# A change to a kernel

A Trainium2 kernel in raw Bass. Each change is traced through the code before it is run; then its result is given, and at the end why.

## The inputs

The reference program's inputs, by name, type and shape:

~~~text
dense_ctx: float32 [1024, 16]
ids: int32 [1024, 32]
tbl_0: float32 [1250, 64]
tbl_1: float32 [12500, 64]
tbl_2: float32 [12500, 64]
tbl_3: float32 [1250, 64]
tbl_4: float32 [125000, 64]
tbl_5: float32 [1250, 64]
tbl_6: float32 [1000, 64]
tbl_7: float32 [12500, 64]
tbl_8: float32 [12500, 64]
tbl_9: float32 [1250, 64]
tbl_10: float32 [12500, 64]
tbl_11: float32 [1250, 64]
tbl_12: float32 [125000, 64]
tbl_13: float32 [125000, 64]
tbl_14: float32 [1000, 64]
tbl_15: float32 [1000, 64]
tbl_16: float32 [12500, 64]
tbl_17: float32 [1000, 64]
tbl_18: float32 [12500, 64]
tbl_19: float32 [1000, 64]
tbl_20: float32 [12500, 64]
tbl_21: float32 [1000, 64]
tbl_22: float32 [1250, 64]
tbl_23: float32 [1000, 64]
tbl_24: float32 [1250, 64]
tbl_25: float32 [1250, 64]
tbl_26: float32 [1000, 64]
tbl_27: float32 [1000, 64]
tbl_28: float32 [1250, 64]
tbl_29: float32 [1000, 64]
tbl_30: float32 [1000, 64]
tbl_31: float32 [1000, 64]
W_top1: float32 [512, 512]
b_top1: float32 [512]
W_top2: float32 [512, 256]
b_top2: float32 [256]
W_top3: float32 [256, 1]
L0_rec_kernel: float32 [64, 496, 64]
~~~

## The kernel

This version passes the check below.

~~~python
import numpy as np
import concourse.bass as bass
from concourse import mybir
from contextlib import ExitStack
BATCH, FIELDS, EMBED, DENSE = 1024, 32, 64, 16
PAIRS = FIELDS * (FIELDS - 1) // 2
HID1, HID2 = 512, 256
P = 128
TILES = FIELDS // 2
SIZE = 256
BLOCKS = BATCH // SIZE
SUBS = SIZE // P
K_ORDER = []
for tile in range(TILES):
    K_ORDER += [((tile, s), (tile, s + 1)) for s in range(0, tile - 1, 2)]
    if tile % 4 == 3:
        K_ORDER.append(((tile - 2, tile - 3), (tile, tile - 1)))
    if tile % 8 == 7:
        K_ORDER.append((tile, None))
NK = len(K_ORDER)
WIDE = (8, 9, 10, 11)
IN_PASSES = [((tile, 0), (tile, 1)) for tile in range(2, TILES)] + [((tile, 2), (tile, 3)) for tile in WIDE]
DOUBLES = [double for double in K_ORDER if double not in IN_PASSES]
ND = len(DOUBLES)
QUADS = ND // 2
SLOTS = 16
ZGROUPS, ZROWS = 2, 4
PASSES = [(tile,) if tile in WIDE else (tile, tile + 1) for tile in range(2, TILES) if tile in WIDE or tile % 2 == 0]
NP = len(PASSES) * SUBS
SUMS = 16
SIDE_ROWS = 2 * (QUADS - SLOTS)
assert NK == 62 and ND == 44 and QUADS == 22 and NP == 18 and len(WIDE) == 4 and 2 * SIDE_ROWS + 8 == 32
def k_of(d):
    return K_ORDER.index(DOUBLES[d])
def self_tile(tile, bank, half, side):
    return tile - 7 + 4 * side + 2 * bank + half
def z_row(d, bank, half, side):
    q, first = divmod(d, 2)
    column_tile = 32 * (2 * first + bank)
    return (side, column_tile + 2 * q + half) if q < SLOTS else (2, column_tile + SIDE_ROWS * side + 2 * (q - SLOTS) + half)
def pass_row(tile, bank, field):
    return 8 * (tile - 2) + 4 * bank + field
def wide_row(tile, bank, field):
    return 32 * WIDE.index(tile) + 2 * SIDE_ROWS + 4 * bank + field - 4
WIDE_DONE = SUBS * (PASSES.index(WIDE[-1:]) + 1)
def tile_of(d):
    return DOUBLES[d][0] if DOUBLES[d][1] is None else DOUBLES[d][1][0]
def pass_of(j):
    return PASSES[j // SUBS], j % SUBS
URING, PRING, CRING, RING, LANES = 3, 8, 3, 5, 8
BURST = 4
RATE = (5, 7)
def quads_behind(n):
    return range(max(0, n // 2 - 3), n // 2 - 1) if n % BURST == BURST - 1 else range(0)
LOOKED_UP = BLOCKS * TILES
SMALL, CHUNKS = 1000, 8
PART = SMALL // CHUNKS
SPLIT = ((0, 112), (112, PART))
FIELD_AT = list(range(FIELDS))
for here, there in ((4, 14), (5, 15), (7, 17), (8, 19), (9, 21)):
    FIELD_AT[here], FIELD_AT[there] = there, here
FRONT = (2, 3, 0, 1, 4)
BY_PRODUCT = tuple(m for m, tile in enumerate(FRONT) if tile >= 2)
PRODUCTS, FIRST_SMALL = len(BY_PRODUCT), 4
def tile_at(m):
    b, tile = divmod(m, TILES)
    return b, FRONT[tile] if b == 0 and tile < len(FRONT) else tile
IN_Z_PS = BY_PRODUCT[1:]
def copied_first(m):
    return max([n + 1 for n in range(m) if (n in IN_Z_PS) == (m in IN_Z_PS)], default=0) if m < len(FRONT) else m
def rows_needed(b, tile):
    return b * TILES + max(FRONT.index(t) if b == 0 and t in FRONT else t for t in range(tile + 1)) + 1
def lane_count(m):
    return 32 * SUBS * (m // LANES + (m % LANES not in BY_PRODUCT))
IN_TURN = [m for m in range(LOOKED_UP) if tile_at(m)[1] >= 4 and m not in BY_PRODUCT]
def tiles_in_front(m):
    place = IN_TURN.index(m) if m in IN_TURN else 0
    return max(0, m - LANES + 1, IN_TURN[place - RING] + 1 if place >= RING else 0)
AHEAD = 30
def pieces_in_front(m):
    return max(0, (4 * m - AHEAD) * (ND + NP) // (4 * TILES))
K_FIRST = [min(d for d, double in enumerate(K_ORDER) if (double[1] or double)[0] == tile) for tile in range(2, TILES)] + [NK]
K_AFTER_TILE = [max(0, tile - 3) for tile in range(2, TILES)]
START, GATHER, LANDING = 3.2, 1.25, 2.35
PIECE, QUAD, TURN, TRANSPOSE, COPY, FOLD, FILL, PRODUCT, COMPARE = 0.87, 0.87, 0.17, 0.33, 0.55, 0.5, 0.23, 3.5, 4.8
class Plan:
    def __init__(self):
        self.order, self.before, self.behind, self.quads, self.sums, self.folded = [], [], [], [], [], []
        self.fill = [0] * LOOKED_UP
        self.now, self.copied, self.issued, self.there, self.done, self.here = 5.6, 0, START, [], [], []
        self.open, self.passes, self.summed, self.folds, self.doubles, self.through, self.marks = [], 0, [], 0, 0, [0], [(0, 0, 0)]
        while self.doubles < BLOCKS * ND:
            self.step()
        while self.open:
            self.add_sums(SUMS, 0)
    def landed(self, m):
        while len(self.there) <= m:
            n = len(self.there)
            if n in BY_PRODUCT:
                self.there.append(6.0 + COMPARE * (tile_at(n)[1] - 1) - PRODUCT)
                continue
            self.issued = max(self.issued, self.done[tiles_in_front(n) - 1] if tiles_in_front(n) else 0, self.through[pieces_in_front(n)]) + 2 * SUBS * GATHER
            self.there.append(self.issued - GATHER + LANDING)
        return self.there[m]
    def count(self):
        m = len(self.done)
        return 2 if m >= TILES and m % 2 == 0 else 1
    def next_there(self):
        return self.landed(len(self.done) + self.count() - 1)
    def left(self):
        n = self.doubles
        while n < BLOCKS * ND and rows_needed(n // ND, tile_of(n % ND)) <= len(self.done):
            n += 1
        return n - self.doubles
    def pass_there(self):
        b, j = divmod(self.passes, NP)
        return b < BLOCKS and len(self.open) < CRING and rows_needed(b, pass_of(j)[0][-1]) <= len(self.done)
    def transpose(self, into):
        m, count = len(self.done), self.count()
        if self.next_there() > self.now:
            if m < len(FRONT) and m not in BY_PRODUCT:
                self.fill[m] = int(0.8 * (self.next_there() - self.now) / FILL)
            self.now = self.next_there()
        into.append((m, count))
        if m in BY_PRODUCT:
            self.now = max(self.now + PRODUCT, 6.0 + COMPARE * (tile_at(m)[1] - 1))
        else:
            self.now += TURN + TRANSPOSE * count
        self.done += [self.now] * count
        self.copied = self.now + COPY
    def step(self):
        left, more = self.left(), len(self.done) < LOOKED_UP
        if more and (left == 0 or left == 1 and len(self.done) < TILES):
            if self.next_there() > self.now and self.pass_there():
                self.add_pass()
                return
            self.transpose(self.here)
            if left == 0:
                if self.left() and self.pass_there():
                    self.add_pass()
                if len(self.done) < TILES or not self.left():
                    return
        self.add_double()
    def append(self, what):
        self.order.append(what)
        self.before.append(self.here)
        self.here = []
        self.behind.append([])
        self.quads.append(range(0))
        self.sums.append([])
        self.folded.append(None)
        self.now += PIECE
        self.through.append(self.now + PIECE)
        self.mark()
        self.add_sums(RATE[len(self.open) == CRING or self.doubles >= (BLOCKS - 1) * ND], 2)
    def mark(self, quads=0):
        self.marks.append((self.now, len(self.order), quads or self.marks[-1][2]))
    def in_front(self, m, part):
        first, last = (next(mark[0] for mark in self.marks if mark[1] == n * (ND + NP)) for n in (1, BLOCKS))
        due = first + (last - first) / (4 * (LOOKED_UP - TILES)) * (4 * (m - TILES) - AHEAD + part)
        return max(mark for mark in self.marks if mark[0] <= max(0, due))
    def add_double(self):
        n = self.doubles
        b, d = divmod(n, ND)
        if self.left() and rows_needed(b, tile_of(d)) == len(self.done):
            self.now = max(self.now, self.copied)
        self.append((b, d, None))
        self.doubles += 1
        if n % BURST == BURST - 1:
            if self.pass_there():
                self.add_pass()
            if self.pass_there() and len(self.open) < 2:
                self.add_pass()
            if len(self.done) < LOOKED_UP and self.next_there() <= self.now - 1.5:
                self.transpose(self.behind[-1])
            self.quads[-1] = quads_behind(n)
            self.now += TURN
            for quad in self.quads[-1]:
                self.now += QUAD
                self.mark(quad + 1)
            self.now += TURN
            if self.summed and len(self.order) > self.summed[0] + 3:
                self.summed.pop(0)
                self.folded[-1] = self.folds
                self.folds += 1
                self.now += FOLD
    def add_pass(self):
        b, j = divmod(self.passes, NP)
        self.append((b, None, j))
        self.open.append([len(self.order) - 1, b, j, 0])
        self.passes += 1
    def add_sums(self, count, distance):
        while count > 0 and self.open and self.open[0][0] <= len(self.order) - 1 - distance:
            n, b, j, first = self.open[0]
            end = min(SUMS, first + count)
            count -= end - first
            self.sums[-1].append((b, j, first, end))
            self.open[0][3] = end
            if end == SUMS:
                self.open.pop(0)
                if j == NP - 1:
                    self.summed.append(len(self.order))
PLAN = Plan()
AT = {what: n for n, what in enumerate(PLAN.order)}
PIECES = len(PLAN.order)
SELFS = [(b, d) for b, d, _ in PLAN.order if d is not None and DOUBLES[d][1] is None]
BACK_AT = next(n for n in range(PIECES) if PLAN.quads[n])
assert PIECES == len(AT) == BLOCKS * (ND + NP) and PLAN.folds == BLOCKS
def tower(nc, ids, first_ids, tables, kern, dense, w1, b1, w2, b2, w3, out):
    f32, f32r, u32 = mybir.dt.float32, mybir.dt.float32r, mybir.dt.uint32
    ALU, ACT = mybir.AluOpType, mybir.ActivationFunctionType
    with ExitStack() as ctx:
        def sb(name, shape, dt=f32):
            return ctx.enter_context(nc.sbuf_tensor(name, shape, dt))
        def pb(name, shape):
            return ctx.enter_context(nc.psum_tensor(name, shape, f32))
        def sem(name):
            return ctx.enter_context(nc.semaphore(name))
        k_sb = sb("k_sb", [P, NK, 2, P])
        rows = sb("rows", [P, TILES, BATCH])
        nat = sb("nat", [P, RING, SUBS, P])
        nat03 = sb("nat03", [P, 2, SUBS, 4, P])
        prod = sb("prod", [P, PRING, 2, 2, SIZE])
        with nc.sbuf_tensor("id_row", [1, 2 * SIZE * PRODUCTS], f32r) as id_row, nc.sbuf_tensor("one_row", [1, PART], f32r) as one_row:
            pass
        pass_prod = sb("pass_prod", [P, CRING, 2, 2, SIZE])
        z_nat = sb("z_nat", [P, 2, SUBS, P])
        z_wide = sb("z_wide", [P, SUBS, P])
        zT = sb("zT", [P, ZROWS, BATCH])
        by_self = sb("by_self", [P, 2, 2, SIZE])
        w3_sb = sb("w3_sb", [P, HID2 // P])
        b1_sb = sb("b1_sb", [P, HID1 // P])
        b2_sb = sb("b2_sb", [P, HID2 // P])
        ids_sb = sb("ids_sb", [P, BATCH // P * FIELDS], u32)
        ident = sb("ident", [P, P])
        sel = sb("sel", [P, 62])
        w1_sb, w2_sb = rows[:, :, 0:P], rows[:, 0:HID1 * HID2 // P // P, P:2 * P]
        def cols_of(b):
            return slice(b * SIZE, (b + 1) * SIZE)
        k_flat = k_sb.rearrange("p d s n -> p (d s n)")
        small = [rows[0:PART, n, 2 * SIZE:] for n in range(4)]
        ones = [rows[0:PART, 4 + n, 2 * SIZE:] for n in range(12)] + [zT[0:PART, n, 2 * SIZE:] for n in range(4)]
        for t in range(2, PRODUCTS):
            spare = k_flat[0:PART, (NK - 20 * (t - 1)) * 2 * P:(NK - 20 * (t - 2)) * 2 * P].rearrange("p (x n) -> p x n", n=2 * SIZE)
            small += [spare[:, CHUNKS + h] for h in range(2)]
            ones += [spare[:, c] for c in range(CHUNKS)]
        small = [table.rearrange("p (c n) -> p c n", c=CHUNKS) for table in small]
        one_line = prod.rearrange("p r b s n -> p (r b s n)")[0:1]
        y_sb, row_number = prod[:, PRING - 1, 1, 1], nat03[:, 1, SUBS - 1, 3, 0:CHUNKS]
        small_ids = one_line[:, 0:2 * SIZE * PRODUCTS].bitcast(u32)
        id_numbers = prod.rearrange("p r b s n -> p (r b s n)")[0:PART, 20 * SIZE:20 * SIZE + 2 * SIZE * PRODUCTS].rearrange("p (t n) -> p t n", t=PRODUCTS)
        one_line = one_line[:, 8 * SIZE:8 * SIZE + PART]
        def h1T(g, cols):
            return k_flat[:, g * BATCH + cols.start:g * BATCH + cols.stop]
        def h2T(g, cols):
            return k_flat[:, (4 + g) * BATCH + cols.start:(4 + g) * BATCH + cols.stop]
        u_ps = pb("u_ps", [P, URING, 2, 2, SIZE])
        t_ps = pb("t_ps", [P, 2, SUBS, P])
        z_ps = pb("z_ps", [P, 2, SIZE])
        id_ps = [u_ps[0:PART, URING - 1, n].rearrange("p h n -> p (h n)") for n in range(2)]
        u_flat = u_ps.rearrange("p r h s n -> p (r h) (s n)")
        def h_ps(n):
            return u_flat[:, n % 6, :]
        ids_in, ident_zero, ident_ready = sem("ids_in"), sem("ident_zero"), sem("ident_ready")
        row_number_ready, ones_ready = sem("row_number_ready"), sem("ones_ready")
        small_ids_in, small_table_in = sem("small_ids_in"), [sem(f"small_table_in{t}") for t in range(PRODUCTS)]
        one_line_ready, one_row_ready, ids_copied, id_row_ready, ids_spread = sem("one_line_ready"), sem("one_row_ready"), sem("ids_copied"), sem("id_row_ready"), sem("ids_spread")
        sel_zero, sel_ready = sem("sel_zero"), sem("sel_ready")
        gathered = [sem(f"gathered{s}") for s in range(LANES)]
        transposed, rows_ready, by_self_in = sem("transposed"), sem("rows_ready"), sem("by_self_in")
        k_in = [sem(f"k_in{n}") for n in range(TILES)]
        u_ready, prod_ready, summed, z_out = sem("u_ready"), sem("prod_ready"), sem("summed"), sem("z_out")
        turned_back, nat_ready, wide_zero = sem("turned_back"), sem("nat_ready"), sem("wide_zero")
        z_zero, pass_summed, z_transposed, zT_out = sem("z_zero"), sem("pass_summed"), sem("z_transposed"), sem("zT_out")
        dense_in = [sem(f"dense_in{b}") for b in range(BLOCKS)]
        w1_in, w2_in, small_in = sem("w1_in"), sem("w2_in"), sem("small_in")
        h1_ps_ready, h1_ready, h2_ps_ready, h2_ready = sem("h1_ps_ready"), sem("h1_ready"), sem("h2_ps_ready"), sem("h2_ready")
        y_ps_ready, y_ready, stored = sem("y_ps_ready"), sem("y_ready"), sem("stored")
        def nat_of(m, s):
            b, tile = tile_at(m)
            return nat03[:, b % 2, s, tile, :] if tile < 4 else nat[:, IN_TURN.index(m) % RING, s, :]
        block_done = [max(AT[b, ND - 1, None], AT[b, None, NP - 1]) + 1 for b in range(BLOCKS)]
        block = ctx.enter_context(nc.Block())
        @block.gpsimd
        def _(pool):
            nc.gpsimd.memset(ident[:], 0.0).then_inc(ident_zero, 1)
            pool.wait_ge(ident_zero, 1)
            nc.gpsimd.affine_select(out=ident[:], in_=ident[:], compare_op=ALU.not_equal, fill=1.0, base=0,
                                    pattern=[[-1, P]], channel_multiplier=1).then_inc(ident_ready, 1)
            nc.gpsimd.iota(row_number[:], [[1, CHUNKS]], base=0, channel_multiplier=CHUNKS,
                           allow_small_or_imprecise_dtypes=True).then_inc(row_number_ready, 1)
            pool.wait_ge(ids_in, 16)
            for m in range(LOOKED_UP):
                if m in BY_PRODUCT:
                    continue
                b, tile = tile_at(m)
                if tiles_in_front(m):
                    pool.wait_ge(transposed, tiles_in_front(m))
                if tile == 0 and b >= 2:
                    pool.wait_ge(prod_ready, AT[b - 2, None, NP - 1] + 1)
                for n in range(SUBS):
                    for h in range(2):
                        _, pieces, quads = PLAN.in_front(m, 2 * n + h)
                        if pieces:
                            pool.wait_ge(u_ready, pieces)
                        if quads:
                            pool.wait_ge(summed, quads)
                        f = 2 * tile + h
                        col = (b * SUBS + n) * FIELDS + f
                        pool.indirect_dma_start(
                            nat_of(m, n)[:, h * EMBED:(h + 1) * EMBED], None, tables[f],
                            bass.IndirectOffsetOnAxis(ids_sb[:, col:col + 1], 0)).then_inc(gathered[m % LANES], 16)
            for m in range(LOOKED_UP - LANES, LOOKED_UP):
                pool.wait_ge(gathered[m % LANES], lane_count(m))
        @block.sync
        def _(sp):
            sp.dma_start(ids_sb[:], ids).then_inc(ids_in, 16)
            sp.dma_start(small_ids, first_ids).then_inc(small_ids_in, 16)
            def small_load(t):
                for h in range(2):
                    table = tables[FIRST_SMALL + 2 * t + h].rearrange("(p c) n -> p c n", c=CHUNKS)
                    for first, end in SPLIT:
                        sp.dma_start(small[2 * t + h][first:end], table[first:end]).then_inc(small_table_in[t], 16)
            for t in range(PRODUCTS):
                small_load(t)
            def by_self_load(n):
                b, d = SELFS[n]
                tile = DOUBLES[d][0]
                sp.wait_ge(rows_ready, b * TILES + tile + 1)
                if n > 0:
                    sp.wait_ge(prod_ready, AT[SELFS[n - 1] + (None,)] + 1)
                for bank in range(2):
                    for half in range(2):
                        t = self_tile(tile, bank, half, 0)
                        sp.dma_start(by_self[EMBED * half:EMBED * (half + 1), :, bank, :],
                                     rows[EMBED * (1 - bank):EMBED * (2 - bank), t:t + 5:4, cols_of(b)]).then_inc(by_self_in, 16)
            def dense_load(b):
                sp.dma_start(z_nat[:, b % 2, :, P - DENSE:P], dense[:, b * SUBS:(b + 1) * SUBS, :]).then_inc(dense_in[b], 16)
            for n, (first, end) in enumerate(zip(K_FIRST, K_FIRST[1:])):
                if K_AFTER_TILE[n] == 8:
                    by_self_load(0)
                if n == 0:
                    sp.wait_ge(gathered[FRONT.index(0)], lane_count(FRONT.index(0)))
                if K_AFTER_TILE[n]:
                    sp.wait_ge(transposed, K_AFTER_TILE[n])
                sp.dma_start(k_sb[:, first:end], kern[:, first:end]).then_inc(k_in[n + 2], 16)
            sp.dma_start(w3_sb[:], w3).then_inc(small_in, 16)
            sp.dma_start(b1_sb[:], b1).then_inc(small_in, 16)
            sp.dma_start(b2_sb[:], b2).then_inc(small_in, 16)
            sp.wait_ge(z_zero, 1)
            dense_load(0)
            dense_load(1)
            by_self_load(1)
            sp.wait_ge(prod_ready, block_done[0])
            sp.dma_start(w1_sb, w1).then_inc(w1_in, 16)
            sp.dma_start(w2_sb, w2).then_inc(w2_in, 16)
            for b in range(1, BLOCKS):
                by_self_load(2 * b)
                if b + 1 < BLOCKS:
                    sp.wait_ge(z_transposed, b)
                    dense_load(b + 1)
                by_self_load(2 * b + 1)
            sp.wait_ge(y_ready, 1)
            sp.dma_start(out.rearrange("o (k n) -> (o k) n", k=4), y_sb[0:P:32, :]).then_inc(stored, 16)
            sp.wait_ge(stored, 16)
        @block.scalar
        def _(act):
            def rows_out(m, count):
                b, tile = tile_at(m)
                act.wait_ge(transposed, m + count)
                if m in IN_Z_PS:
                    nc.scalar.activation(rows[:, tile, cols_of(b)], z_ps[:, 0], ACT.Copy).then_inc(rows_ready, 1)
                else:
                    nc.scalar.activation(rows[:, tile:tile + count, cols_of(b)],
                                         t_ps[:, 0:count].rearrange("p t n c -> p t (n c)"), ACT.Copy).then_inc(rows_ready, count)
            def add_along(b, j, first, end):
                tiles, s = pass_of(j)
                if first == 0:
                    act.wait_ge(prod_ready, AT[b, None, j] + 1)
                    if b > 0 and tiles == WIDE[0:1] and s == 0:
                        act.wait_ge(summed, b * QUADS)
                for x in range(first, end):
                    bank, t, field = x // 8, x // 4 % 2, x % 4
                    of = pass_prod[:, (b * NP + j) % CRING, bank, t, field * EMBED:(field + 1) * EMBED]
                    if tiles[0] in WIDE and t == 1:
                        row = wide_row(tiles[0], bank, 4 + field)
                        to = z_wide[:, s, row:row + 1]
                    else:
                        row = pass_row(tiles[0] if tiles[0] in WIDE else tiles[t], bank, field)
                        to = z_nat[:, b % 2, s, row:row + 1]
                    op = nc.scalar.activation(of, of, ACT.Copy, accum_out=to)
                if end == SUMS:
                    op.then_inc(pass_summed, 1)
            def z_evacuate(b, g):
                act.wait_ge(summed, b * QUADS + min(QUADS, (g + 1) * SLOTS))
                if g == 0:
                    nc.scalar.activation(zT[:, 0:2, cols_of(b)], z_ps[:], ACT.Copy).then_inc(z_out, 1)
                else:
                    nc.scalar.activation(zT[:, 2, cols_of(b)], z_ps[:, 0, :], ACT.Copy).then_inc(z_out, 1)
            def zT_evacuate(b):
                act.wait_ge(z_transposed, b + 1)
                nc.scalar.activation(zT[:, ZROWS - 1, cols_of(b)], t_ps[:, 0].rearrange("p n c -> p (n c)"), ACT.Copy).then_inc(zT_out, 1)
            act.wait_ge(ident_ready, 1)
            nc.scalar.activation(y_sb[:, 0:1], ident[:, 0:1], ACT.Copy)
            for t in range(PRODUCTS):
                act.wait_ge(ids_spread, t + 1)
                nc.scalar.activation(id_numbers[:, t], id_ps[t % 2], ACT.Copy).then_inc(ids_copied, 1)
            for n, (b, d, j) in enumerate(PLAN.order):
                for m, count in PLAN.before[n]:
                    if m == len(FRONT):
                        act.wait_ge(z_zero, 1)
                        act.wait_ge(wide_zero, 1)
                    rows_out(m, count)
                for which in PLAN.sums[n]:
                    add_along(*which)
                for m, count in PLAN.behind[n]:
                    rows_out(m, count)
                if n == BACK_AT:
                    act.wait_ge(turned_back, 1)
                    nc.scalar.activation(nat03[:, 0, :, 2:4, :].rearrange("p s t c -> p t s c"), t_ps[:], ACT.Copy).then_inc(nat_ready, 1)
                for q in PLAN.quads[n]:
                    if q % QUADS in (SLOTS - 1, QUADS - 1):
                        z_evacuate(q // QUADS, q % QUADS // SLOTS)
                if PLAN.folded[n] is not None:
                    zT_evacuate(PLAN.folded[n])
            z_evacuate(BLOCKS - 1, ZGROUPS - 1)
            act.wait_ge(small_in, 48)
            def h1_out(n):
                m, cols = n % 4, slice(n // 4 * 512, (n // 4 + 1) * 512)
                act.wait_ge(h1_ps_ready, n + 1)
                nc.scalar.activation(h1T(m, cols), h_ps(n), ACT.Relu, bias=b1_sb[:, m:m + 1]).then_inc(h1_ready, 1)
            for n in range(8):
                h1_out(n)
            for n in range(4):
                m, cols = n % 2, slice(n // 2 * 512, (n // 2 + 1) * 512)
                act.wait_ge(h2_ps_ready, n + 1)
                nc.scalar.activation(h2T(m, cols), h_ps(8 + n), ACT.Relu, bias=b2_sb[:, m:m + 1]).then_inc(h2_ready, 1)
            act.wait_ge(y_ps_ready, 1)
            nc.scalar.activation(y_sb[0:97, :], h_ps(12)[0:97, 0:(BATCH // 4)], ACT.Copy).then_inc(y_ready, 1)
        @block.vector
        def _(dve):
            nc.vector.memset(one_line, 1.0).then_inc(one_line_ready, 1)
            nc.vector.memset(sel[:], 0.0).then_inc(sel_zero, 1)
            nc.vector.memset(z_nat[:], 0.0).then_inc(z_zero, 1)
            nc.vector.memset(z_wide[:], 0.0).then_inc(wide_zero, 1)
            dve.wait_ge(one_line_ready, 1)
            nc.vector.tensor_copy(one_row[:], one_line).then_inc(one_row_ready, 1)
            dve.wait_ge(sel_zero, 1)
            nc.vector.memset(sel[0:EMBED, 30:31], 1.0).then_inc(sel_ready, 1)
            nc.vector.memset(sel[EMBED:P, 31:32], 1.0).then_inc(sel_ready, 1)
            dve.wait_ge(small_ids_in, 16)
            for t in range(PRODUCTS):
                part = slice(2 * SIZE * t, 2 * SIZE * (t + 1))
                nc.vector.tensor_copy(id_row[:, part], small_ids[:, part]).then_inc(id_row_ready, 1)
            dve.wait_ge(row_number_ready, 1)
            for n in range(PRODUCTS * CHUNKS):
                t, c = divmod(n, CHUNKS)
                dve.wait_ge(ids_copied, t + 1)
                for h in range(2):
                    half = slice(SIZE * h, SIZE * (h + 1))
                    nc.vector.tensor_scalar(ones[n][:, half], id_numbers[:, t, half], row_number[0:PART, c:c + 1], None, ALU.is_equal).then_inc(ones_ready, 1)
            def multiply_double(n, b, d):
                u, a = u_ps[:, n % URING], b * ND + d
                to = prod[:, a % PRING]
                dve.wait_ge(u_ready, n + 1)
                if a >= PRING:
                    dve.wait_ge(summed, (a - PRING) // 2 + 1)
                one, two = DOUBLES[d]
                if two is not None:
                    by = rows[:, one[1]:two[1] + 1:two[1] - one[1], cols_of(b)]
                    nc.vector.tensor_tensor(to, u, by.unsqueeze(1).to_broadcast([P, 2, 2, SIZE]), ALU.mult).then_inc(prod_ready, 1)
                else:
                    dve.wait_ge(by_self_in, 64 * (SELFS.index((b, d)) + 1))
                    nc.vector.tensor_tensor(to, u, by_self.rearrange("p s b n -> p b s n"), ALU.mult).then_inc(prod_ready, 1)
            def multiply_pass(n, b, j):
                u, k = u_ps[:, n % URING], b * NP + j
                dve.wait_ge(u_ready, n + 1)
                if k >= CRING:
                    dve.wait_ge(pass_summed, k - CRING + 1)
                tiles, s = pass_of(j)
                if tiles[0] in WIDE:
                    if b == 0:
                        dve.wait_ge(nat_ready, 1)
                    by = nat03[:, b % 2, s].rearrange("p (x t) n -> p x (t n)", x=2).unsqueeze(1)
                else:
                    by = nat03[:, b % 2, s, 0:2].rearrange("p t n -> p (t n)").unsqueeze(1).unsqueeze(1)
                nc.vector.tensor_tensor(pass_prod[:, k % CRING], u, by.to_broadcast([P, 2, 2, SIZE]), ALU.mult).then_inc(prod_ready, 1)
            for n, (b, d, j) in enumerate(PLAN.order):
                if d is not None:
                    multiply_double(n, b, d)
                else:
                    multiply_pass(n, b, j)
        @block.tensor
        def _(pe):
            def fill(n, count):
                if count and n >= URING:
                    pe.wait_ge(prod_ready, n - URING + 1)
                for _ in range(count):
                    nc.tensor.matmul(u_ps[:, n % URING, 0, 0, 0:P], ident[:], ident[:], start=True, stop=True)
            def transpose(m, count, folds, turned):
                for t in range(m, m + count):
                    pe.wait_ge(gathered[t % LANES], lane_count(t))
                pe.wait_ge(rows_ready, copied_first(m))
                if folds:
                    pe.wait_ge(zT_out, folds)
                if turned:
                    pe.wait_ge(nat_ready, 1)
                for t in range(count):
                    for s in range(SUBS):
                        op = nc.tensor.transpose(t_ps[:, t, s, :], nat_of(m + t, s), ident[:])
                op.then_inc(transposed, count)
            def turn_back(tiles):
                pe.wait_ge(rows_ready, tiles)
                for t in range(2):
                    for s in range(SUBS):
                        op = nc.tensor.transpose(t_ps[:, t, s, :], rows[:, 2 + t, s * P:(s + 1) * P], ident[:])
                op.then_inc(turned_back, 1)
            def spread_ids(t):
                pe.wait_ge(id_row_ready, t + 1)
                if t >= 2:
                    pe.wait_ge(ids_copied, t - 1)
                nc.tensor.matmul(id_ps[t % 2], one_row[:], id_row[:, 2 * SIZE * t:2 * SIZE * (t + 1)], start=True, stop=True).then_inc(ids_spread, 1)
            def look_up(m):
                t = tile_at(m)[1] - 2
                place = z_ps[:, 0] if m in IN_Z_PS else t_ps[:, 0].rearrange("p s n -> p (s n)")
                pe.wait_ge(small_table_in[t], 16 * len(SPLIT) * 2)
                if copied_first(m):
                    pe.wait_ge(rows_ready, copied_first(m))
                for c in range(CHUNKS):
                    for h in range(2):
                        pe.wait_ge(ones_ready, 2 * (t * CHUNKS + c) + h + 1)
                        op = nc.tensor.matmul(place[EMBED * h:EMBED * (h + 1)], small[2 * t + h][:, c],
                                              ones[t * CHUNKS + c][:, SIZE * h:SIZE * (h + 1)], start=c == 0, stop=c == CHUNKS - 1)
                op.then_inc(transposed, 1)
            def fold(b, tiles):
                pe.wait_ge(pass_summed, (b + 1) * NP)
                pe.wait_ge(dense_in[b], 16)
                pe.wait_ge(rows_ready, tiles)
                if b > 0:
                    pe.wait_ge(zT_out, b)
                for s in range(SUBS):
                    op = nc.tensor.transpose(t_ps[:, 0, s, :], z_nat[:, b % 2, s, :], ident[:])
                op.then_inc(z_transposed, 1)
            def interact(n, b, d):
                if n >= URING:
                    pe.wait_ge(prod_ready, n - URING + 1)
                pe.wait_ge(rows_ready, rows_needed(b, tile_of(d)))
                for side in range(2):
                    u = u_ps[:, n % URING, :, side, :]
                    if DOUBLES[d][1] is not None:
                        tile = DOUBLES[d][side][0]
                        for h in range(2):
                            part = slice(EMBED * h, EMBED * (h + 1))
                            op = nc.tensor.matmul(u[:, h, :], k_sb[part, k_of(d), side, :], rows[part, tile, cols_of(b)], start=True, stop=True)
                    else:
                        for turn in range(2):
                            for h in range(2):
                                half = turn ^ h
                                tile = self_tile(DOUBLES[d][0], h, half, side)
                                part, into = slice(EMBED * h, EMBED * (h + 1)), slice(EMBED * half, EMBED * (half + 1))
                                op = nc.tensor.matmul(u[into, h, :], k_sb[part, k_of(d), side, into],
                                                      rows[part, tile, cols_of(b)], start=True, stop=True)
                op.then_inc(u_ready, 1)
            def interact_pass(n, b, j):
                tiles, s = pass_of(j)
                at = b * SIZE + s * P
                if n >= URING:
                    pe.wait_ge(prod_ready, n - URING + 1)
                pe.wait_ge(rows_ready, rows_needed(b, tiles[-1]))
                for t, tile in enumerate(tiles):
                    k = K_ORDER.index(((tile, 0), (tile, 1)))
                    for h in range(2):
                        part = slice(EMBED * h, EMBED * (h + 1))
                        if tile in WIDE:
                            op = nc.tensor.matmul(u_ps[:, n % URING, h].rearrange("p x n -> p (x n)"), rows[part, tile, at:at + P],
                                                  k_sb[part, k:k + 2].rearrange("p d s n -> p (d s n)"), start=True, stop=True)
                        else:
                            op = nc.tensor.matmul(u_ps[:, n % URING, h, t, :], rows[part, tile, at:at + P],
                                                  k_sb[part, k].rearrange("p s n -> p (s n)"), start=True, stop=True)
                op.then_inc(u_ready, 1)
            def add_up(quad):
                b, q = divmod(quad, QUADS)
                g, slot = divmod(q, SLOTS)
                if slot == 0 and (b, g) != (0, 0):
                    pe.wait_ge(z_out, b * ZGROUPS + g)
                pe.wait_ge(prod_ready, AT[b, 2 * q + 1, None] + 1)
                a, last = 2 * quad, slot == SLOTS - 1 or q == QUADS - 1
                if g == 0:
                    for k in range(4):
                        op = nc.tensor.matmul(z_ps[32 * k:32 * k + 32, :, :], sel[:, 30 - 2 * slot:62 - 2 * slot],
                                              prod[:, (a + k // 2) % PRING, k % 2], start=slot == 0, stop=last)
                else:
                    for side in range(2):
                        row = SIDE_ROWS * side + 2 * slot
                        for k in range(4):
                            op = nc.tensor.matmul(z_ps[32 * k:32 * k + 32, 0, :], sel[:, 30 - row:62 - row],
                                                  prod[:, (a + k // 2) % PRING, k % 2, side], start=slot == side == 0, stop=False)
                    if last:
                        pe.wait_ge(pass_summed, b * NP + WIDE_DONE)
                        for s in range(SUBS):
                            for k in range(4):
                                op = nc.tensor.matmul(z_ps[32 * k:32 * k + 32, 0, s * P:(s + 1) * P], z_wide[:, s, 32 * k:32 * k + 32], ident[:],
                                                      start=False, stop=s == SUBS - 1)
                op.then_inc(summed, 1)
            pe.wait_ge(ident_ready, 1)
            pe.wait_ge(one_row_ready, 1)
            fill(0, 4)
            for t in range(PRODUCTS):
                spread_ids(t)
            pe.wait_ge(sel_ready, 2)
            k_here, tiles, folds = 1, 0, 0
            for n, (b, d, j) in enumerate(PLAN.order):
                for m, count in PLAN.before[n]:
                    fill(n, PLAN.fill[m])
                    if m in BY_PRODUCT:
                        look_up(m)
                    else:
                        transpose(m, count, folds, n > BACK_AT)
                    tiles += count
                needed = tile_of(d) if d is not None else pass_of(j)[0][-1]
                while k_here < needed:
                    k_here += 1
                    pe.wait_ge(k_in[k_here], 16)
                if d is not None:
                    interact(n, b, d)
                else:
                    interact_pass(n, b, j)
                for m, count in PLAN.behind[n]:
                    transpose(m, count, folds, n > BACK_AT)
                    tiles += count
                if n == BACK_AT:
                    turn_back(tiles)
                for quad in PLAN.quads[n]:
                    add_up(quad)
                if PLAN.folded[n] is not None:
                    fold(PLAN.folded[n], tiles)
                    folds += 1
            for quad in range(BLOCKS * QUADS - BURST // 2, BLOCKS * QUADS):
                add_up(quad)
            def h1_product(n):
                m, cols = n % 4, slice(n // 4 * 512, (n // 4 + 1) * 512)
                for r in range(ZROWS):
                    op = nc.tensor.matmul(h_ps(n), w1_sb[:, r * (HID1 // P) + m, :], zT[:, r, cols], start=r == 0, stop=r == ZROWS - 1)
                op.then_inc(h1_ps_ready, 1)
            pe.wait_ge(w1_in, 16)
            pe.wait_ge(z_out, (BLOCKS - 2) * ZGROUPS)
            pe.wait_ge(zT_out, BLOCKS - 2)
            pe.wait_ge(prod_ready, PIECES)
            for n in range(4):
                h1_product(n)
            pe.wait_ge(z_out, BLOCKS * ZGROUPS)
            pe.wait_ge(zT_out, BLOCKS)
            for n in range(4, 8):
                if n >= 6:
                    pe.wait_ge(h1_ready, n - 5)
                h1_product(n)
            pe.wait_ge(w2_in, 16)
            for n in range(4):
                m, cols = n % 2, slice(n // 2 * 512, (n // 2 + 1) * 512)
                pe.wait_ge(h1_ready, max(4 * (n // 2 + 1), n + 3))
                for g in range(HID1 // P):
                    op = nc.tensor.matmul(h_ps(8 + n), w2_sb[:, g * (HID2 // P) + m, :], h1T(g, cols), start=g == 0, stop=g == HID1 // P - 1)
                op.then_inc(h2_ps_ready, 1)
            pe.wait_ge(small_in, 48)
            for g in range(HID2 // P):
                for k in range(4):
                    if k % 2 == 0:
                        pe.wait_ge(h2_ready, k + g + 1)
                    op = nc.tensor.matmul(h_ps(12)[32 * k:32 * k + 1, 0:(BATCH // 4)], w3_sb[:, g:g + 1], h2T(g, slice(k * (BATCH // 4), (k + 1) * (BATCH // 4))),
                                          start=g == 0, stop=g == HID2 // P - 1)
            op.then_inc(y_ps_ready, 1)
def kernel(**inputs):
    import concourse.bacc as bacc
    from concourse.bass_utils import run_bass_kernel_spmd
    nc = bacc.Bacc("TRN2", target_bir_lowering=False, num_devices=1)
    arrays = {}
    def dram(name, a):
        a = np.ascontiguousarray(a)
        arrays[name] = a
        return nc.dram_tensor(name, a.shape, mybir.dt.from_np(a.dtype), kind="ExternalInput").ap()
    k_in = np.asarray(inputs["L0_rec_kernel"])
    w1_in = np.asarray(inputs["W_top1"])
    first = [r * (2 * FIELDS - r - 1) // 2 - r - 1 for r in range(FIELDS)]
    k_rows = np.zeros((2, EMBED, NK, 2, 2, EMBED), k_in.dtype)
    w1_rows = np.zeros((ZROWS, P, HID1), w1_in.dtype)
    for k, double in enumerate(K_ORDER):
        for side in range(2):
            for bank in range(2):
                for half in range(2):
                    if double[1] is not None:
                        tile, s = double[side]
                        moves, other = FIELD_AT[2 * tile + bank], FIELD_AT[2 * s + half]
                    else:
                        t = self_tile(double[0], bank, half, side)
                        moves, other = FIELD_AT[2 * t + bank], FIELD_AT[2 * t + 1 - bank]
                    pair = first[min(moves, other)] + max(moves, other)
                    k_rows[bank, :, k, side, half] = k_in[:, pair] if moves > other else k_in[:, pair].T
                    if double in DOUBLES:
                        w1_rows[z_row(DOUBLES.index(double), bank, half, side)] = w1_in[pair]
                    elif s >= 2:
                        w1_rows[2, wide_row(tile, bank, 2 * s + half)] = w1_in[pair]
                    else:
                        w1_rows[ZROWS - 1, pass_row(tile, bank, 2 * s + half)] = w1_in[pair]
    w1_rows[ZROWS - 1, P - DENSE:P] = w1_in[PAIRS:]
    ids = np.asarray(inputs["ids"])[:, FIELD_AT]
    first_ids = ids[0:SIZE, FIRST_SMALL:FIRST_SMALL + 2 * PRODUCTS].T.reshape(1, -1).view(np.uint32)
    ids = ids.reshape(BATCH // P, P, FIELDS).transpose(1, 0, 2).reshape(P, -1).view(np.uint32)
    args = [dram("ids", ids), dram("first_ids", first_ids), [dram(f"tbl_{f}", np.asarray(inputs[f"tbl_{f}"])) for f in FIELD_AT],
            dram("kern", k_rows.reshape(P, NK, 2, P)), dram("dense", np.asarray(inputs["dense_ctx"]).reshape(BATCH // P, P, DENSE).transpose(1, 0, 2)),
            dram("w1", w1_rows.transpose(1, 0, 2).reshape(P, -1, P)), dram("b1", np.asarray(inputs["b_top1"]).reshape(-1, P).T),
            dram("w2", np.asarray(inputs["W_top2"]).reshape(-1, P, HID2).transpose(1, 0, 2).reshape(P, -1, P)),
            dram("b2", np.asarray(inputs["b_top2"]).reshape(-1, P).T),
            dram("w3", np.asarray(inputs["W_top3"]).reshape(-1, P).T)]
    out = nc.dram_tensor("out", (1, BATCH), mybir.dt.float32, kind="ExternalOutput").ap()
    tower(nc, *args, out)
    r = run_bass_kernel_spmd(nc, [arrays], core_ids=[0])
    return r.results[0]["out"].reshape(BATCH, 1)
~~~

## The check

Each version is built for the chip and then run in the instruction-level simulator with its race detector on. The run must end, and the outputs must be finite and agree with the reference within bounds. A version can fail by a data race, a semaphore race, a deadlock, NaN or inf, wrong values, a read of memory that it has not written, or a refusal by the build. The simulator fills memory that was never written with NaN and refuses most reads of bytes that still belong to an earlier tile.

## Change 1, to the kernel above

~~~diff
--- before.py
+++ after.py
@@ -18,7 +18,7 @@
     if tile % 8 == 7:
         K_ORDER.append((tile, None))
 NK = len(K_ORDER)
-WIDE = (8, 9, 10, 11)
+WIDE = (6, 7, 8, 9, 10, 11, 12, 13)
 IN_PASSES = [((tile, 0), (tile, 1)) for tile in range(2, TILES)] + [((tile, 2), (tile, 3)) for tile in WIDE]
 DOUBLES = [double for double in K_ORDER if double not in IN_PASSES]
 ND = len(DOUBLES)
@@ -29,7 +29,7 @@
 NP = len(PASSES) * SUBS
 SUMS = 16
 SIDE_ROWS = 2 * (QUADS - SLOTS)
-assert NK == 62 and ND == 44 and QUADS == 22 and NP == 18 and len(WIDE) == 4 and 2 * SIDE_ROWS + 8 == 32
+assert NK == 62 and ND == 40 and QUADS == 20 and NP == 22 and len(WIDE) == 8 and 2 * SIDE_ROWS + 16 == 32
 def k_of(d):
     return K_ORDER.index(DOUBLES[d])
 def self_tile(tile, bank, half, side):
@@ -39,14 +39,19 @@
     column_tile = 32 * (2 * first + bank)
     return (side, column_tile + 2 * q + half) if q < SLOTS else (2, column_tile + SIDE_ROWS * side + 2 * (q - SLOTS) + half)
 def pass_row(tile, bank, field):
-    return 8 * (tile - 2) + 4 * bank + field
+    return 16 * (tile // 2 - 1) + 8 * bank + 4 * (tile % 2) + field
 def wide_row(tile, bank, field):
-    return 32 * WIDE.index(tile) + 2 * SIDE_ROWS + 4 * bank + field - 4
-WIDE_DONE = SUBS * (PASSES.index(WIDE[-1:]) + 1)
+    column_tile, half = divmod(WIDE.index(tile), 2)
+    return 32 * column_tile + 2 * SIDE_ROWS + 8 * half + 4 * bank + field - 4
+NW = len(WIDE) * SUBS
 def tile_of(d):
     return DOUBLES[d][0] if DOUBLES[d][1] is None else DOUBLES[d][1][0]
 def pass_of(j):
     return PASSES[j // SUBS], j % SUBS
+def by_scalar(j):
+    return pass_of(j)[0][0] in WIDE
+def wide_passes(k):
+    return k // NP * NW + sum(by_scalar(j) for j in range(k % NP))
 URING, PRING, CRING, RING, LANES = 3, 8, 3, 5, 8
 BURST = 4
 RATE = (5, 7)
@@ -93,6 +98,9 @@
             self.step()
         while self.open:
             self.add_sums(SUMS, 0)
+        if self.folds < BLOCKS:
+            self.folded[-1] = self.folds
+            self.folds += 1
     def landed(self, m):
         while len(self.there) <= m:
             n = len(self.there)
@@ -187,7 +195,10 @@
     def add_pass(self):
         b, j = divmod(self.passes, NP)
         self.append((b, None, j))
-        self.open.append([len(self.order) - 1, b, j, 0])
+        if by_scalar(j):
+            self.open.append([len(self.order) - 1, b, j, 0])
+        elif j == NP - 1:
+            self.summed.append(len(self.order))
         self.passes += 1
     def add_sums(self, count, distance):
         while count > 0 and self.open and self.open[0][0] <= len(self.order) - 1 - distance:
@@ -198,8 +209,6 @@
             self.open[0][3] = end
             if end == SUMS:
                 self.open.pop(0)
-                if j == NP - 1:
-                    self.summed.append(len(self.order))
 PLAN = Plan()
 AT = {what: n for n, what in enumerate(PLAN.order)}
 PIECES = len(PLAN.order)
@@ -270,7 +279,7 @@
         transposed, rows_ready, by_self_in = sem("transposed"), sem("rows_ready"), sem("by_self_in")
         k_in = [sem(f"k_in{n}") for n in range(TILES)]
         u_ready, prod_ready, summed, z_out = sem("u_ready"), sem("prod_ready"), sem("summed"), sem("z_out")
-        turned_back, nat_ready, wide_zero = sem("turned_back"), sem("nat_ready"), sem("wide_zero")
+        turned_back, nat_ready, wide_zero, pass_reduced = sem("turned_back"), sem("nat_ready"), sem("wide_zero"), sem("pass_reduced")
         z_zero, pass_summed, z_transposed, zT_out = sem("z_zero"), sem("pass_summed"), sem("z_transposed"), sem("zT_out")
         dense_in = [sem(f"dense_in{b}") for b in range(BLOCKS)]
         w1_in, w2_in, small_in = sem("w1_in"), sem("w2_in"), sem("small_in")
@@ -382,11 +391,11 @@
                 for x in range(first, end):
                     bank, t, field = x // 8, x // 4 % 2, x % 4
                     of = pass_prod[:, (b * NP + j) % CRING, bank, t, field * EMBED:(field + 1) * EMBED]
-                    if tiles[0] in WIDE and t == 1:
+                    if t == 1:
                         row = wide_row(tiles[0], bank, 4 + field)
                         to = z_wide[:, s, row:row + 1]
                     else:
-                        row = pass_row(tiles[0] if tiles[0] in WIDE else tiles[t], bank, field)
+                        row = pass_row(tiles[0], bank, field)
                         to = z_nat[:, b % 2, s, row:row + 1]
                     op = nc.scalar.activation(of, of, ACT.Copy, accum_out=to)
                 if end == SUMS:
@@ -475,8 +484,8 @@
             def multiply_pass(n, b, j):
                 u, k = u_ps[:, n % URING], b * NP + j
                 dve.wait_ge(u_ready, n + 1)
-                if k >= CRING:
-                    dve.wait_ge(pass_summed, k - CRING + 1)
+                if k >= CRING and by_scalar((k - CRING) % NP):
+                    dve.wait_ge(pass_summed, wide_passes(k - CRING + 1))
                 tiles, s = pass_of(j)
                 if tiles[0] in WIDE:
                     if b == 0:
@@ -485,6 +494,13 @@
                 else:
                     by = nat03[:, b % 2, s, 0:2].rearrange("p t n -> p (t n)").unsqueeze(1).unsqueeze(1)
                 nc.vector.tensor_tensor(pass_prod[:, k % CRING], u, by.to_broadcast([P, 2, 2, SIZE]), ALU.mult).then_inc(prod_ready, 1)
+                if not by_scalar(j):
+                    row = pass_row(tiles[0], 0, 0)
+                    if b >= 2:
+                        dve.wait_ge(z_transposed, b - 1)
+                    dve.wait_ge(prod_ready, n + 1)
+                    nc.vector.tensor_reduce(z_nat[:, b % 2, s, row:row + SUMS], pass_prod[:, k % CRING].rearrange("p h t (f n) -> p (h t f) n", f=4),
+                                            mybir.AxisListType.X, ALU.add).then_inc(pass_reduced, 1)
             for n, (b, d, j) in enumerate(PLAN.order):
                 if d is not None:
                     multiply_double(n, b, d)
@@ -533,7 +549,8 @@
                                               ones[t * CHUNKS + c][:, SIZE * h:SIZE * (h + 1)], start=c == 0, stop=c == CHUNKS - 1)
                 op.then_inc(transposed, 1)
             def fold(b, tiles):
-                pe.wait_ge(pass_summed, (b + 1) * NP)
+                pe.wait_ge(pass_summed, (b + 1) * NW)
+                pe.wait_ge(pass_reduced, (b + 1) * (NP - NW))
                 pe.wait_ge(dense_in[b], 16)
                 pe.wait_ge(rows_ready, tiles)
                 if b > 0:
@@ -596,7 +613,7 @@
                             op = nc.tensor.matmul(z_ps[32 * k:32 * k + 32, 0, :], sel[:, 30 - row:62 - row],
                                                   prod[:, (a + k // 2) % PRING, k % 2, side], start=slot == side == 0, stop=False)
                     if last:
-                        pe.wait_ge(pass_summed, b * NP + WIDE_DONE)
+                        pe.wait_ge(pass_summed, (b + 1) * NW)
                         for s in range(SUBS):
                             for k in range(4):
                                 op = nc.tensor.matmul(z_ps[32 * k:32 * k + 32, 0, s * P:(s + 1) * P], z_wide[:, s, 32 * k:32 * k + 32], ident[:],
~~~

### Trace

1. The hunks, in order:
   - `WIDE` grows from four tiles to eight (6 to 13). This alters `IN_PASSES`, `DOUBLES`, `PASSES` and the constants in the assert.
   - `pass_row` and `wide_row` get new layouts in `z_nat` and `z_wide`. `WIDE_DONE` becomes `NW`, and `by_scalar` and `wide_passes` are new.
   - `Plan.__init__` adds a last fold if one is missing.
   - `add_pass` puts only wide passes in `self.open`. For a narrow last pass it appends to `summed` directly, and `add_sums` loses its append.
   - New semaphore `pass_reduced`.
   - `add_along` serves wide passes only.
   - `multiply_pass` waits on `pass_summed` only for wide slots, and narrow passes get a `tensor_reduce` into `z_nat`.
   - `fold` waits on `pass_summed` and `pass_reduced`; `add_up` waits for `(b + 1) * NW`.

2. Constants. `IN_PASSES` has 14 + 8 = 22 entries, so ND = 62 - 22 = 40 and QUADS = 20. `PASSES` is (2,3), (4,5), (6), (7), ..., (13), (14,15): 11 entries, NP = 22. SIDE_ROWS = 2 * 4 = 8, and 16 + 16 = 32. The assert holds. ND + NP stays 62.

3. Row layouts. For a narrow pair (2,3), `pass_row(2, 0, 0)` is 0 and the rows run bank 8, tile 4, field 1, giving 0 to 15. For (14,15) the start is 16 * 6 = 96, the end 111, below the dense columns at 112. Wide tile 6 starts at 32, and tile 7 interleaves at 36, with bank 1 at 40 and 44. `wide_row(6, 0, 4)` = 16 and `wide_row(7, 1, 7)` = 16 + 8 + 4 + 3 = 31, inside column tile 0. Tile 13 ends at 96 + 31 = 127. No overlap appears, and the host weights use the same functions.

4. The reduce. Its input is `pass_prod` as [128, 16, 64] and its output is 16 columns of `z_nat`, both in SBUF, reduced along the free dimension on VectorE. The Trainium skill's VectorE page says same-engine read-after-write needs a semaphore. `dve.wait_ge(prod_ready, n + 1)` supplies it, because each piece increments once and piece n is the newest. The index order (h t f) matches 8 * bank + 4 * t + field. `z_nat` was zeroed on the same queue earlier, and the PE reads it only after `pass_reduced`. Reuse of a `z_nat` parity waits `z_transposed` at b - 1. This closes.

5. Slot reuse of `pass_prod`. For a wide k - 3 the wait is `wide_passes(k - 2)`. For k = 7 that counts j = 4 only, so 1, which is the first wide pass. A narrow k - 3 slot was read by the reduce on the DVE itself, and the DVE's later waits on `prod_ready` or `u_ready` cover that read. The counts are consistent.

6. Does the widened set touch anything that was timed to tile 8? A wide product reads `nat03[:, b % 2, s]` over all four tiles, and in block 0 tiles 2 and 3 come from `turn_back`. The lines are `if b == 0: dve.wait_ge(nat_ready, 1)` on the DVE, `if n == BACK_AT: turn_back(tiles)` on the PE, and `act.wait_ge(turned_back, 1)` then the copy with `.then_inc(nat_ready, 1)` on ScalarE. Question: do wide passes now come before `BACK_AT`?

7. `BACK_AT` is the first piece with quads. `quads_behind(3)` is range(0, 0). `quads_behind(7)` is range(0, 2). So `BACK_AT` is the piece of double 7. New doubles: d0 = ((1,0),(3,2)), d1 = (4,2)(4,3), d2 = (5,2)(5,3), d3 = (6,4)(6,5), d4 = (7,4)(7,5), d5 = ((5,4),(7,6)), d6 = (7, None), d7 = (8,4)(8,5). Double 7 needs tile 8, that is 9 tiles in `done`.

8. The plan by hand. Landing times: m0 7.3, m1 12.1, m2 9.3, m3 14.3, m4 16.9, m5 19.3, m6 24.3, m7 29.3. After m0 `now` = 10.8, after m1 15.6, after m2 16.1, after m3 16.6. Four tiles are done, d0 is possible and pass 0 is there: piece 0 = p0, now 17.47. Then m4 goes to 20.97 and piece 1 = d0, 21.84. Then m5, 22.34, and piece 2 = d1, 23.21.

9. Next, left = 1 and m6 (24.3) is not there. p1 is available: piece 3, 24.08. Still earlier than 24.3 and (4,5) needs 6 rows, which are done: piece 4 = p2, 24.95. Then m6 is taken, 25.45, and piece 5 = d2, 26.32. m7 lands at 29.3. p3 becomes piece 6, 27.19. Now j = 4 is tiles (6,), `rows_needed(0, 6)` = 7, seven tiles are done and `open` is empty: piece 7 = p4, 28.06, a wide pass. j = 5 follows as piece 8, 28.93. j = 6 needs tile 7, so m7 is taken and piece 9 = d3. Doubles 4 to 7 come later, so `BACK_AT` is at least 13.

10. Run this on the machine. The DVE finishes pieces 0 to 6, so `prod_ready` = 7. At piece 7 it passes `u_ready`, then waits `nat_ready` >= 1. The PE issues pieces 7, 8 and 9, whose waits are `prod_ready` >= 5, 6, 7. At piece 10 it needs `prod_ready` >= 10 - 3 + 1 = 8. That increment belongs to piece 7's product. `turn_back` is behind this wait in the PE queue, at piece 13 or later.

11. Can another line supply `nat_ready`? Its only increment is in the ScalarE branch `n == BACK_AT`, which itself waits `turned_back`, incremented only in `turn_back`. No gather writes block 0 tiles 2 and 3 either, since they are in `BY_PRODUCT`. So DVE waits for ScalarE, ScalarE for PE, and PE for DVE. The cycle is closed on every schedule, since every arc is a fixed queue position.

12. Was the older order safe by the same count? There j = 4, 5 were (6,7), narrow, and the first wide pass needed tile 8, the same tile that double 7 region uses. The change moves the first wide pass two tiles ahead while `BACK_AT` still hangs on double 7. The difference is real.

13. Remaining places, briefly. In `add_up`, the last quad waits `(b + 1) * NW`, all wide passes of the block, and `pass_summed` now has NW increments per block. The plan's own indexing into `through` starts at m = 8 with entry 1 and at m = 9 with entry 5, both present by then. No build refusal is visible in the operands.

14. Weighing. The layouts, the reduce and the counts hold. The certain fault is in block 0: piece 7 on VectorE waits for `nat_ready` while TensorE stops at piece 10 before it reaches `turn_back`. The forecast is a deadlock early in the run, before any output exists.

Verdict before the run: it deadlocks (chance of passing: 3 in 100).

### Result

The version deadlocked.

~~~text
DeadlockException: Deadlock detected!
simulate(): machine quiescent with 19 timeline(s) still parked — deadlock:
  Core 0: DVE waits for ACT, ACT waits for DVE.
  Core 0: DVE is stuck at I-2747 (TensorTensor, kernel.py:496): nat_ready (Sem148) is 0 and must be >= 1. ACT I-1477 (Activation, kernel.py:429) would add 1, but comes 45 instructions after I-1428, where ACT is stuck.
  Core 0: ACT is stuck at I-1428 (Activation, kernel.py:400): prod_ready (Sem144) is 7 and must be >= 8. DVE I-2747 (TensorTensor, kernel.py:496) would
~~~

## Trying a fix

Step 10 found the cycle: DVE I-2747 is piece 7's product, short of `nat_ready` 1. The message adds a shorter arc: ACT I-1428 wants `prod_ready` 8 for that pass's sums, 45 instructions before its `nat_ready` copy. `BACK_AT` must follow the first wide pass.

~~~diff
--- before.py
+++ after.py
@@ -214,5 +214,5 @@
 PIECES = len(PLAN.order)
 SELFS = [(b, d) for b, d, _ in PLAN.order if d is not None and DOUBLES[d][1] is None]
-BACK_AT = next(n for n in range(PIECES) if PLAN.quads[n])
+BACK_AT = AT[0, None, PASSES.index(WIDE[0:1]) * SUBS]
 assert PIECES == len(AT) == BLOCKS * (ND + NP) and PLAN.folds == BLOCKS
 def tower(nc, ids, first_ids, tables, kern, dense, w1, b1, w2, b2, w3, out):
~~~

At piece 7 the PE turns tiles 2 and 3 back behind its own matmuls, waiting only on `rows_ready` 7. ScalarE copies them before any sum of that pass, since sums lag two pieces, and VectorE proceeds. Later transposes still wait for `nat_ready`. The risk is a hidden fault: `summed` no longer follows the last sums, so a fold could precede sums it awaits. Chance of passing: 66 in 100.

The patched version passed the check.

The run confirms that the closed wait is gone and that the simulator meets no second fault; the patched version was not run on a chip. The patch cures the fault and keeps the whole change, but the transpose of tile 7 now waits for the `nat_ready` copy. "`BACK_AT` must follow the first wide pass" is false: earlier pieces from 0 on, or piece 8, also serve. `add_double` still plans folds without checking that the block's sums are placed.

## Why change 1 failed

An increment that sits behind a wait on a result that the waiter makes only after its own blocked wait never comes; the code's queue order and the message give this rule. `BACK_AT` hung on double 7. In the original kernel that double was ((5,4),(7,6)) and needed tile 7, while the first wide pass needed tile 8. After the change double 7 is ((8,4),(8,5)) and needs tile 8, while the first wide pass needs only tile 6, so that pass and its first sums come before `BACK_AT`. A chip would hang too, as the cycle lies in fixed queue positions and semaphore counts (not run).

The trace in hindsight. The forecast of the trace was right. Steps 9 and 10 decided it. Step 11, "ScalarE for PE", is false: ScalarE does not reach the `turned_back` wait but stops in `add_along`, so the reported cycle is DVE and ACT alone. The trace's TensorE stop at piece 10 also follows from the code, but the message shown does not name it. Step 7, "So `BACK_AT` is the piece of double 7", is false: `self.quads[-1]` is set after `add_pass`, so the quads go to the pass appended behind double 7, one piece later; the bound in step 9 still holds. Step 12, "the same tile that double 7 region uses", is false: in the original kernel double 7 needed tile 7, one before the first wide pass. The pass of the patched version bears out the trace's closing of layouts, reduce and counts in the simulator.

To carry over. When a change moves a consumer earlier or its producer later in a planned order, compare the places of the two on each queue, and look on the producer's queue for earlier waits on that consumer's own result.
